# A change to a kernel

A Trainium2 kernel in raw Bass. Each change is traced through the code before it is run; then its result is given, and at the end why.

## The inputs

The reference program's inputs, by name, type and shape:

~~~text
x: float32 [8192, 128]
adj: float32 [8192, 8192]
L0_gnn_weight: float32 [128, 128]
L1_gnn_W_msg: float32 [128, 128]
L1_gnn_b_msg: float32 [128]
L1_gnn_W_ih: float32 [384, 128]
L1_gnn_W_hh: float32 [384, 128]
L1_gnn_b_ih: float32 [384]
L1_gnn_b_hh: float32 [384]
~~~

## The kernel

This version passes the check below. Parts that the changes do not touch are left out, as marked.

~~~python
import concourse.bass as bass
from concourse import mybir
from contextlib import ExitStack
def gnn_resnorm_kernel(nc, adj_blocks, x_t, x, w0, wmsg_t, b_msg, wih_t, whh_t, b_ih, b_hh, out):
    f32, f32r = mybir.dt.float32, mybir.dt.float32r
    ALU, ACT = mybir.AluOpType, mybir.ActivationFunctionType
    D = 128
    N = x.shape[0]
    W = 512
    NT = N // W
    KC = W // 128
    LN_EPS, DEG_EPS = 1e-5, 1e-6
    NP, NU, WP = N // 1024, 32, 1024
# ... lines 14 to 25 left out
        mult = stage_products(P)
# ... lines 27 to 52 left out
    assert sorted(R for R, _ in groups[:NP]) == list(range(NP))
# ... lines 54 to 101 left out
        begin, _, kind, of = min(ready)
# ... lines 103 to 148 left out
    rows2 = [i for i in range(NT - 1, -1, -1) if i not in whole]
    rows3 = [10, 2, 12, 0, 11, 1, 14, 7, 3, 4, 15, 6, 8, 5, 9, 13]
    T2 = [(i, k) for i in rows2 for k in range(NT - 1, -1, -1) if not early(i, k)]
    N2 = len(T2)
# ... lines 153 to 155 left out
    NN = len(T2)
    end3 = {i: max(n for n in range(N2, NN) if T2[n][0] == i) for i in rows3}
    start3 = {i: min(n for n in range(N2, NN) if T2[n][0] == i) for i in rows3}
    gru_at, g = {}, -100
    for i in rows3:
# ... lines 161 to 168 stand in the diff
    def normed_row(n, d):
        return next((i for i in rows2 if end2[i] + d == n), None)
    def gru_row(n, d):
        return next((i for i in rows3[:-1] if gru_at[i] + d == n), None)
    def half(h):
        return slice(h * HW, (h + 1) * HW)
# ... lines 175 to 189 left out
    NHI = 3
    x_rows = x.rearrange("(t p) f -> p t f", p=128)
    out_rows = out.rearrange("(t p) f -> p t f", p=128)
    ctx = ExitStack()
    with ctx:
        def sb(name, shape, dt=f32, at=ctx):
            return at.enter_context(nc.sbuf_tensor(name, shape, dt))
        def sem(name):
            return ctx.enter_context(nc.semaphore(name))
# ... lines 199 to 201 left out
        x1s = sb("x1s", [128, N // 128, 2, D], f32r)
        with ExitStack() as s:
            pool3 = sb("pool3", [128, 3, KC * W], at=s)
        hi = sb("hi", [128, NHI, KC, W], f32r)
        with ExitStack() as s:
            feat0 = sb("feat0", [128, N // 128, D], at=s)
        tall = sb("tall", [128, W])
        xin = sb("xin", [128, 2, KC, D])
# ... lines 210 to 222 stand in the diff
        with ExitStack() as s:
            colsum = sb("colsum", [128, 2, WP], at=s)
# ... lines 225 to 237 stand in the diff
            return feat0[:, R * WP // 128:(R + 1) * WP // 128, :].rearrange("p c d -> p (c d)")
        stats = sb("stats", [128, 2, KC, 6])
        mv = sb("mv", [128, 2, KC, 2])
        var = sb("var", [128, 2, KC, 1])
        rstd = sb("rstd", [128, 2, KC, 1])
        dege = sb("dege", [128, WP // 128])
        dinv = sb("dinv", [128, N // 128])
        mhalf = sb("mhalf", [128, WP // 128])
# ... lines 246 to 257 stand in the diff
        bmsg_s = sb("bmsg_s", [128, 1])
# ... lines 259 to 272 stand in the diff
            if s < 12:
                return kept[:, s - 4]
            if s < 15:
# ... lines 276 to 281 left out
        def group_bank(g, h):
            return bank[(g + len(groups)) % 2 * 2 + h]
        def low(n):
            s = slot_of2[n]
            return lo[:, s] if s < 4 else more_lo[:, s - 15]
        slot_in = [sem(f"slot_in{s}") for s in range(17)]
# ... lines 288 to 294 stand in the diff
            sem("sum_done"), sem("csum_ready"), sem("deg_done"), sem("deg_ready"), sem("dinv_ready"))
        supp_done, feat0_ready, prod_done, evicted, seeded, half_done, last_out = (
            sem("supp_done"), sem("feat0_ready"), sem("prod_done"), sem("evicted"), sem("seeded"),
            sem("half_done"), sem("last_out"))
        hi_ready, lo_ready, tile_done = sem("hi_ready"), sem("lo_ready"), sem("tile_done")
        first_done, tall_ready, turned = sem("first_done"), sem("tall_ready"), sem("turned")
        own_ready = sem("own_ready")
        y_ready, stats_ready, var_ready, veps_ready, rstd_ready = (
# ... lines 303 to 318 stand in the diff
        @block.sync
        def _(sp):
            def load(s, i, k):
                P, Q, rows = i // 2, k // 2, (i % 2) * W
                for h in range(2):
                    src = adj_blocks[P * 8 + (P - Q) % 8, 2 * (k % 2) + h, :, :, rows:rows + W]
                    sp.dma_start(raw(s)[:, 2 * h:2 * h + 2, :], src).then_inc(slot_in[s], 16)
# ... lines 326 to 355 left out
        def _(pe):
# ... lines 357 to 371 left out
            def product(P, j):
# ... lines 373 to 382 left out
                for u in range(2):
                    for h in range(2):
                        mm = pe.matmul(group_bank(g, h)[:, :], feat0[:, j * 2 + u, :],
# ... lines 386 to 388 left out
                mm.then_inc(prod_done, 1)
            def add_self(P, g, begins):
                for c in range(WP // 128):
                    pe.matmul(group_bank(g, c // KC)[:, c % KC * 128:(c % KC + 1) * 128],
                              feat0[:, P * WP // 128 + c, :], ident[:, :],
# ... lines 394 to 401 stand in the diff
                    pe.wait_ge(slot_in[slot_of1[n]], loads1[n] * 16)
                for u in range(2):
                    mm = pe.matmul(group_bank(g, h)[:, :], feat0[:, j * 2 + u, :],
                                   unit(slot_of1[n])[:, u, h * W:(h + 1) * W], start=False,
                                   stop=j == 4 * P + 3 and u == 1, skip_group_check=True)
                if h == 0:
                    mm.then_inc(prod_done, 1)
                elif j == 4 * P + 3:
                    mm.then_inc(half_done, 1)
# ... lines 411 to 464 left out
            def turn(i):
# ... lines 466 to 468 left out
                else:
                    pe.wait_ge(tall_ready, rows2.index(i) + 1)
                if q >= 2:
                    pe.wait_ge(y_ready, q - 1)
                for c in range(KC):
                    of = part[:, i * W + c * 128:i * W + (c + 1) * 128] if i in whole else tall[:, c * 128:(c + 1) * 128]
                    mm = pe.transpose(tr[q % 2][:, c * D:(c + 1) * D], of, ident[:, :])
# ... lines 476 to 525 stand in the diff
                if h == 1:
                    pe.wait_ge(agg_ready, G)
                for c in range(KC):
                    ah, al = hi[:, n % NHI, c, half(h)], low(n)[:, c, half(h)]
                    fh, fl = x1s[:, k * KC + c, 0, :], x1s[:, k * KC + c, 1, :]
                    pe.matmul(acc[:, half(h)], fh, ah, start=h == 1 and n == NN - 2 and c == 0, stop=False,
                              skip_group_check=True)
                    pe.matmul(acc[:, half(h)], fh, al, start=False, stop=False, skip_group_check=True)
                    mm = pe.matmul(acc[:, half(h)], fl, ah, start=False, stop=n == NN - 1 and c == KC - 1,
# ... lines 535 to 571 stand in the diff
            layer0(0)
            turn(whole[0])
            layer0(1)
            layer1(0)
            for n in range(1, NN - 2):
# ... lines 577 to 587 left out
                if i is not None:
                    msg_step(i)
                i = gru_row(n, 5)
                if i is not None:
                    h_step(i)
# ... lines 593 to 601 stand in the diff
            last_tile(NN - 1, 0)
            last_h(0)
            last_msg(0)
            last_h(1)
            last_tile(NN - 2, 1)
# ... lines 607 to 619 stand in the diff
                act.activation(dege[:, :], p_deg[:, 0:WP // 128], ACT.Copy, bias=DEG_EPS).then_inc(deg_ready, 1)
                act.wait_ge(supp_done, P + 1)
                act.wait_ge(dinv_ready, P + 1)
                for c in range(WP // 128):
                    ins = act.activation(feat0[:, t0 + c, :], p_supp[c // KC][:, (c % KC) * D:(c % KC + 1) * D], ACT.Copy,
                                         scale=dinv[:, t0 + c:t0 + c + 1])
                ins.then_inc(feat0_ready, 1)
            def leave(t):
# ... lines 628 to 632 left out
                for h in range(2):
                    i = 2 * R + h
                    ins = act.activation(part[:, i * W:(i + 1) * W], group_bank(g, h)[:, :], ACT.Copy)
# ... lines 636 to 665 left out
            def x1_hi(i):
                q = norm_no[i]
                act.wait_ge(x1_ready, q + 1)
                act.activation(x1s[:, i * KC:(i + 1) * KC, 0, :], y[:, q % 2], ACT.Copy).then_inc(x1_hi_ready, 1)
            def spill(i):
                j = rows2.index(i)
                act.wait_ge(tile_done, end2[i] + 1)
                act.wait_ge(tall_ready, j + 1)
# ... lines 674 to 723 stand in the diff
            hi_tile(2)
            x1_hi(whole[1])
            hi_f0(2)
            x1_hi(whole[0])
            for n in range(3, NN):
# ... lines 729 to 731 left out
                if i is not None:
                    spill(i)
                i = normed_row(n, 5)
                if i is not None:
                    x1_hi(i)
                if n == N2 // 4:
# ... lines 738 to 743 stand in the diff
                    msg_step(i)
                i = gru_row(n, 9)
                if i is not None:
                    rz_step(i)
# ... lines 748 to 753 stand in the diff
            last_n(0)
            last_relu(1)
            last_rz(1)
            last_n(1)
        @block.vector
        def _(dve):
# ... lines 760 to 767 stand in the diff
            folds = 0
            for P in range(NP):
                own = [t for t in stage_units(P) if t[0] == P]
                for R, j in stage_units(P):
                    n = at1[(R, j)]
                    of = unit(slot_of1[n])
# ... lines 774 to 776 left out
                    if (R, j) == own[0]:
# ... lines 778 to 781 left out
                        else:
                            dve.tensor_tensor(colsum[:, 0, :], row_sums(P), of[:, 0, :], ALU.add)
                            dve.tensor_copy(colsum[:, 1, :], of[:, 1, :]).then_inc(sum_done, 1)
                    elif R == P:
                        dve.tensor_tensor(cs, cs, slot(slot_of1[n]), ALU.add).then_inc(sum_done, 1)
                    elif j == 0:
                        dve.tensor_tensor(row_sums(R), of[:, 0, :], of[:, 1, :], ALU.add).then_inc(sum_done, 1)
                    else:
                        dve.tensor_tensor(row_sums(R), row_sums(R), of[:, 0, :], ALU.add).then_inc(fold_done, 1)
                        folds += 1
                        dve.wait_ge(fold_done, folds)
                        dve.tensor_tensor(row_sums(R), row_sums(R), of[:, 1, :], ALU.add).then_inc(sum_done, 1)
                    if n == row_ends[P]:
# ... lines 795 to 805 stand in the diff
                ins = dve.tensor_tensor(flat(low(n)), flat(raw(slot_of2[n])), flat(hi[:, n % NHI]).bitcast(f32),
                                        ALU.subtract)
                if n < N2:
                    ins = dve.tensor_tensor(f0[:, n % 2, :, 1, :], feat0[:, k * KC:(k + 1) * KC, :],
                                            f0[:, n % 2, :, 0, :].bitcast(f32), ALU.subtract)
                ins.then_inc(lo_ready, 1)
            def norm_stats(at, src):
                for c in range(KC):
                    ins = dve.bn_stats(stats[:, at % 2, c, :], src(c))
                ins.then_inc(stats_ready, 1)
                dve.wait_ge(stats_ready, at + 1)
                for c in range(KC):
                    ins = dve.bn_aggr(mv[:, at % 2, c, :], stats[:, at % 2, c, :])
                ins.then_inc(var_ready, 1)
            def normalize(at, src, dst):
                dve.wait_ge(rstd_ready, at + 1)
                for c in range(KC):
                    ins = dve.tensor_scalar(dst(c), src(c), mv[:, at % 2, c, 0:1], rstd[:, at % 2, c, :],
                                            ALU.subtract, ALU.mult)
                return ins
# ... lines 826 to 862 left out
            def agg_step(i):
                g = gru_no[i]
                acc = acc1[(len(rows2) + g) % 2]
                dve.wait_ge(tile_done, end3[i] + 1)
                if g:
                    dve.wait_ge(msg_done, g)
                if i in whole:
                    ins = dve.tensor_copy(tall[:, :], acc[:, :])
                else:
                    dve.wait_ge(spilled, rows2.index(i) + 1)
                    ins = dve.tensor_tensor(tall[:, :], part[:, i * W:(i + 1) * W], acc[:, :], ALU.add)
# ... lines 874 to 885 stand in the diff
                dve.tensor_tensor(msgl[:, :], msgt[:, :], msgh[:, :].bitcast(f32), ALU.subtract).then_inc(msg_split, 1)
            def npre_step(i):
                g = gru_no[i]
# ... lines 889 to 919 stand in the diff
                    dve.wait_ge(half_done, 1)
                else:
                    dve.wait_ge(prod_done, len(products))
                rows = part[:, (2 * groups[g][0] + h) * W:(2 * groups[g][0] + h + 1) * W]
                dve.tensor_copy(rows, group_bank(g, h)[:, :]).then_inc(last_out, 1)
            def last_sum():
                i, acc = last_row, acc1[(len(rows2) + G) % 2]
                dve.wait_ge(halves_done, 1)
                dve.wait_ge(msg_done, G)
                dve.wait_ge(spilled, rows2.index(i) + 1)
                dve.tensor_tensor(tall[:, half(0)], part[:, i * W:i * W + HW], acc[:, half(0)], ALU.add).then_inc(agg_ready, 1)
                dve.tensor_tensor(tall[:, half(1)], part[:, i * W + HW:(i + 1) * W], acc[:, half(1)], ALU.add)\
                   .then_inc(half_sum, 1)
            def last_sum2():
                dve.wait_ge(halves_done, 2)
                dve.wait_ge(half_sum, 1)
                dve.tensor_tensor(tall[:, half(1)], tall[:, half(1)], acc1[(len(rows2) + G + 1) % 2][:, half(1)], ALU.add)\
                   .then_inc(agg_ready, 1)
            def last_lo(h):
                dve.wait_ge(msg_ready, 2 * G + 2 + 2 * h)
# ... lines 940 to 976 stand in the diff
            split_lo(1)
            own_step(whole[1])
# ... lines 979 to 983 left out
            x1_step(whole[1])
            x1_lo(whole[1])
# ... lines 986 to 994 stand in the diff
                    if i // 2 >= SELF_PANELS:
                        own_step(i)
                i = normed_row(n, 3)
                if i is not None:
# ... lines 999 to 1003 left out
                if i is not None:
                    x1_lo(i)
                i = gru_row(n, 3)
                if i is not None:
                    agg_step(i)
                if n == N2 // 4:
                    split_weights()
                i = gru_row(n, 5)
                if i is not None:
                    x1t_lo(i)
                i = gru_row(n, 7)
                if i is not None:
                    msg_lo(i)
                i = gru_row(n, 9)
                if i is not None:
                    npre_step(i)
                i = gru_row(n, 11)
                if i is not None:
# ... lines 1022 to 1035 stand in the diff
            last_newt(0)
            last_lo(1)
            last_norm(0)
# ... lines 1039 to 1042 left out
        def _(pool):
            pool.memset(ident[:, :], 0.0).then_inc(consts, 1)
# ... lines 1045 to 1052 left out
            def load_rows(q):
# ... lines 1054 to 1058 left out
                pool.dma_start(xin[:, q % 2], x_rows[:, i * KC:(i + 1) * KC, :]).then_inc(xin_in[q % 2], 16)
            def deviation(at):
                pool.wait_ge(var_ready, at + 1)
                pool.tensor_tensor(var[:, at % 2], mv[:, at % 2, :, 1:2], eps_ln[:, :, :], ALU.add).then_inc(veps_ready, 1)
                pool.wait_ge(veps_ready, at + 1)
                pool.tensor_tensor(rstd[:, at % 2], var[:, at % 2], mhalf[:, 0:KC].rearrange("p (c o) -> p c o", o=1), ALU.pow)\
                    .then_inc(rstd_ready, 1)
            load_rows(0)
            load_rows(1)
            for q in range(NT):
# ... lines 1069 to 1075 stand in the diff
            for h in range(2):
                at, own = NT + G, slice(2 * h, 2 * h + 2)
                pool.wait_ge(var_ready, at + 1 + h)
                pool.tensor_tensor(var[:, at % 2, own], mv[:, at % 2, own, 1:2], eps_ln[:, own, :], ALU.add).then_inc(veps_ready, 1)
                pool.wait_ge(veps_ready, at + 1 + h)
                pool.tensor_tensor(rstd[:, at % 2, own], var[:, at % 2, own],
                                   mhalf[:, 0:2].rearrange("p (c o) -> p c o", o=1), ALU.pow).then_inc(rstd_ready, 1)
            pool.wait_ge(stored[0], NT // 2 * 16)
            pool.wait_ge(stored[1], (NT // 2 - 1) * 16)
def kernel(x, adj, L0_gnn_weight, L1_gnn_W_msg, L1_gnn_b_msg, L1_gnn_W_ih, L1_gnn_W_hh, L1_gnn_b_ih, L1_gnn_b_hh):
# ... lines 1086 to 1088 left out
    W, NP, D = 1024, 8, 128
# ... lines 1090 to 1113 left out
~~~

## The check

Each version is built for the chip and then run in the instruction-level simulator with its race detector on. The run must end, and the outputs must be finite and agree with the reference within bounds. A version can fail by a data race, a semaphore race, a deadlock, NaN or inf, wrong values, a read of memory that it has not written, or a refusal by the build. The simulator fills memory that was never written with NaN and refuses most reads of bytes that still belong to an earlier tile.

## Change 1, to the kernel above

~~~diff
--- before.py
+++ after.py
@@ -161,8 +161,7 @@
         g = max(end3[i], g + 9)
         gru_at[i] = g
     last_row, G, HW = rows3[-1], NT - 1, W // 2
-    TAIL = gru_at[rows3[-2]] + 17 - NN
-    assert end3[last_row] == NN - 1 and last_row in rows2 and gru_at[rows3[-2]] + 11 <= NN - 4
+    assert end3[last_row] == NN - 1 and last_row in rows2 and gru_at[rows3[-2]] + 14 < NN
     norm_rows = whole[::-1] + rows2
     norm_no = {i: q for q, i in enumerate(norm_rows)}
     gru_no = {i: q for q, i in enumerate(rows3)}
@@ -210,13 +209,12 @@
         with ExitStack() as s:
             more = sb("more", [128, 2, KC * W], at=s)
         more_lo = sb("more_lo", [128, 2, KC, W], f32r)
-        x1t = sb("x1t", [128, W])
+        sb("free", [128, W])
         x1th = sb("x1th", [128, W], f32r)
         with ExitStack() as s:
             msgt = sb("msgt", [128, W], at=s)
         msgl = sb("msgl", [128, W], f32r)
-        gr = sb("gr", [128, W])
-        gz = sb("gz", [128, W])
+        rz = sb("rz", [128, KC, 2, D])
         with ExitStack() as s:
             ring = sb("ring", [128, 4, KC * W], at=s)
         lo = sb("lo", [128, 4, KC, W], f32r)
@@ -225,13 +223,13 @@
             xt = sb("xt", [128, WP], at=s)
         with ExitStack() as s:
             f0 = sb("f0", [128, 2, KC, 2, D], f32r, at=s)
-        gn = sb("gn", [128, W])
-        newt = sb("newt", [128, W])
+        gn = sb("gn", [128, KC, D])
+        newt = sb("newt", [128, KC, D])
         x1tl = sb("x1tl", [128, W], f32r)
         msgh = sb("msgh", [128, W], f32r)
         wihh_s = sb("wihh_s", [128, 3 * D], f32r)
         whhh_s = sb("whhh_s", [128, 3 * D], f32r)
-        sb("gap", [128, 2 * D])
+        wihl_s = sb("wihl_s", [128, 3 * D], f32r)
         y = sb("y", [128, 2, KC, D])
         csum = y[:, :, :, :].rearrange("p a c d -> p (a c d)")
         def row_sums(R):
@@ -246,12 +244,10 @@
         eps_ln = sb("eps_ln", [128, KC, 1])
         ones = sb("ones", [128, 1])
         ident = sb("ident", [128, 128])
-        identr = sb("identr", [128, 128], f32r)
         w0_s = sb("w0_s", [128, D])
         wmsg_s = sb("wmsg_s", [128, D])
-        with ExitStack() as s:
-            wih_s = sb("wih_s", [128, 3 * D], at=s)
-        wihl_s = sb("wihl_s", [128, 3 * D], f32r)
+        wih_s = sb("wih_s", [128, 3 * D])
+        bias4 = sb("bias4", [128, 4, D])
         with ExitStack() as s:
             whh_s = sb("whh_s", [128, 3 * D], at=s)
         whhl_s = sb("whhl_s", [128, 3 * D], f32r)
@@ -259,14 +255,19 @@
         bih_s = sb("bih_s", [128, 3])
         bhh_s = sb("bhh_s", [128, 3])
         brz = sb("brz", [128, 2])
-        weights = [(w0_s[:, :], w0), (wmsg_s[:, :], wmsg_t), (wih_s[:, :], wih_t), (whh_s[:, :], whh_t),
-                   (bmsg_s[:, :], b_msg), (bih_s[:, :], b_ih), (bhh_s[:, :], b_hh)]
+        weights = [(wmsg_s[:, :], wmsg_t), (wih_s[:, :], wih_t), (whh_s[:, :], whh_t)]
+        biases = [(bih_s[:, :], b_ih), (bhh_s[:, :], b_hh), (bmsg_s[:, :], b_msg)]
         NW = len(weights)
-        bank = [ctx.enter_context(nc.psum_tensor(f"bank{i}", [128, W], f32)) for i in range(8)]
+        bank = [ctx.enter_context(nc.psum_tensor(f"bank{i}", [128, W], f32)) for i in range(2)]
+        quad = ctx.enter_context(nc.psum_tensor("quad", [128, KC, W], f32))
+        bank += [quad[:, c, :] for c in range(KC)]
+        bank += [ctx.enter_context(nc.psum_tensor(f"bank{i}", [128, W], f32)) for i in (6, 7)]
         p_supp, p_deg = (bank[4], bank[5]), bank[7]
         acc0, acc1, tr = (bank[0], bank[7]), (bank[6], bank[1]), (bank[4], bank[5])
-        p_x, p_rows, p_r, p_z, p_in, p_hn = bank[4], bank[5], bank[0], bank[7], bank[2], bank[3]
-        p_rz2, p_n2, p_msg2 = (bank[0], bank[7]), (bank[2], bank[3]), (bank[4], bank[5])
+        p_x, p_msg = bank[0], bank[7]
+        g_in, g_rz, g_hn = quad[:, :, 0:D], quad[:, :, D:3 * D], quad[:, :, 3 * D:4 * D]
+        g_hidden, g_input = slice(D, 4 * D), slice(0, 3 * D)
+        last_msg_bank = (bank[7], bank[0])
         def slot(s):
             if s < 4:
                 return ring[:, s]
@@ -288,7 +289,7 @@
         xt_in = sem("xt_in")
         xin_in = [sem(f"xin_in{s}") for s in range(2)]
         stored = [sem(f"stored{s}") for s in range(2)]
-        weights_in = sem("weights_in")
+        w0_in, biases_in, weights_in = sem("w0_in"), sem("biases_in"), sem("weights_in")
         consts, zeroed = sem("consts"), sem("zeroed")
         fold_done, brz_ready = sem("fold_done"), sem("brz_ready")
         sum_done, csum_ready, deg_done, deg_ready, dinv_ready = (
@@ -303,16 +304,18 @@
             sem("y_ready"), sem("stats_ready"), sem("var_ready"), sem("veps_ready"), sem("rstd_ready"))
         x1_ready, x1_hi_ready, x1_whole, spilled = (
             sem("x1_ready"), sem("x1_hi_ready"), sem("x1_whole"), sem("spilled"))
-        agg_ready, x1t_done, x1t_ready, x1t_split = (
-            sem("agg_ready"), sem("x1t_done"), sem("x1t_ready"), sem("x1t_split"))
-        w_hi_ready, w_split, h_done = sem("w_hi_ready"), sem("w_split"), sem("h_done")
+        agg_ready, xsum_ready, x1t_done, x1t_ready, x1t_split = (
+            sem("agg_ready"), sem("xsum_ready"), sem("x1t_done"), sem("x1t_ready"), sem("x1t_split"))
+        w_hi_ready, w_split, diag_ready, bias_done, bias_ready = (
+            sem("w_hi_ready"), sem("w_split"), sem("diag_ready"), sem("bias_done"), sem("bias_ready"))
+        gates_seeded, h_done = sem("gates_seeded"), sem("h_done")
         msg_done, msg_ready, msg_split, gates_done, rz_ready = (
             sem("msg_done"), sem("msg_ready"), sem("msg_split"), sem("gates_done"), sem("rz_ready"))
         nmul_done, npre_ready, n_ready = sem("nmul_done"), sem("npre_ready"), sem("n_ready")
-        diff_done, new_ready, rows_done = sem("diff_done"), sem("new_ready"), sem("rows_done")
+        diff_done, new_ready = sem("diff_done"), sem("new_ready")
         out_ready = sem("out_ready")
-        halves_done, half_sum, last_u, last_new, last_stored = (
-            sem("halves_done"), sem("half_sum"), sem("last_u"), sem("last_new"), sem("last_stored"))
+        halves_done, half_sum, last_u, last_stored = (
+            sem("halves_done"), sem("half_sum"), sem("last_u"), sem("last_stored"))
         def group_left(eng, g):
             eng.wait_ge(evicted, g + 1)
         block = ctx.enter_context(nc.Block())
@@ -394,8 +397,11 @@
                               start=begins and g < NP and c % KC == 0, stop=False, skip_group_check=True)
             pe.wait_ge(consts, 2)
             pe.wait_ge(zeroed, 3)
-            pe.wait_ge(weights_in, NW * 16)
+            pe.wait_ge(w0_in, 16)
             support(0)
+            pe.wait_ge(diag_ready, 2)
+            pe.matmul(bank[6][:, :], y[:, 1, 0, :], y[:, 0, :, :].rearrange("p q d -> p (q d)"), start=True, stop=True)\
+              .then_inc(bias_done, 1)
             def half_product(P, j, h):
                 n, g = at1[(P, j)], group_of[(P, j)]
                 if h == 1:
@@ -476,50 +482,38 @@
                 mm.then_inc(turned, 1)
             def x1t_step(i):
                 g = gru_no[i]
-                if g == 0:
-                    pe.wait_ge(y_ready, NT)
-                else:
-                    pe.wait_ge(msg_ready, 2 * g)
+                pe.wait_ge(xsum_ready, g + 1)
+                if g:
+                    pe.wait_ge(x1t_split, g)
                 for c in range(KC):
-                    pe.matmul(p_x[:, c * 128:(c + 1) * 128], x1s[:, i * KC + c, 0, :], identr[:, :], start=True, stop=False,
-                              skip_group_check=True)
-                    mm = pe.matmul(p_x[:, c * 128:(c + 1) * 128], x1s[:, i * KC + c, 1, :], identr[:, :], start=False,
-                                   stop=True, skip_group_check=True)
+                    mm = pe.transpose(p_x[:, c * 128:(c + 1) * 128], xin[:, g % 2, c, :], ident[:, :])
                 mm.then_inc(x1t_done, 1)
             def msg_step(i):
                 g = gru_no[i]
                 pe.wait_ge(agg_ready, g + 1)
-                pe.wait_ge(x1t_ready, g + 1)
-                pe.matmul(p_x[:, :], wmsg_s[:, :], tall[:, :], start=True, stop=True).then_inc(msg_done, 1)
-            def gate(acc, wh, wl, q, xh, xl, start, stop):
-                cols = slice(q * D, (q + 1) * D)
-                pe.matmul(acc[:, :], wh[:, cols], xh, start=start, stop=False, skip_group_check=True)
-                pe.matmul(acc[:, :], wh[:, cols], xl, start=False, stop=False, skip_group_check=True)
-                return pe.matmul(acc[:, :], wl[:, cols], xh, start=False, stop=stop, skip_group_check=True)
+                if g:
+                    pe.wait_ge(msg_ready, 2 * g)
+                pe.matmul(p_msg[:, :], wmsg_s[:, :], tall[:, :], start=True, stop=True).then_inc(msg_done, 1)
+            def gates(c, cols, xh, xl, wh, wl, stop):
+                of = slice(c * 128, (c + 1) * 128)
+                pe.matmul(quad[:, c, cols], xh[:, of], wh[:, :], start=False, stop=False, skip_group_check=True)
+                pe.matmul(quad[:, c, cols], xl[:, of], wh[:, :], start=False, stop=False, skip_group_check=True)
+                return pe.matmul(quad[:, c, cols], xh[:, of], wl[:, :], start=False, stop=stop, skip_group_check=True)
             def h_step(i):
                 g = gru_no[i]
                 pe.wait_ge(x1t_split, g + 1)
-                if g:
-                    pe.wait_ge(npre_ready, g)
-                else:
+                pe.wait_ge(gates_seeded, g + 1)
+                if g == 0:
                     pe.wait_ge(w_split, 1)
-                gate(p_r, whhh_s, whhl_s, 0, x1th[:, :], x1tl[:, :], True, False)
-                gate(p_z, whhh_s, whhl_s, 1, x1th[:, :], x1tl[:, :], True, False)
-                gate(p_hn, whhh_s, whhl_s, 2, x1th[:, :], x1tl[:, :], True, True).then_inc(h_done, 1)
+                for c in range(KC):
+                    mm = gates(c, g_hidden, x1th, x1tl, whhh_s, whhl_s, False)
+                mm.then_inc(h_done, 1)
             def gates_step(i):
                 g = gru_no[i]
                 pe.wait_ge(msg_split, g + 1)
-                gate(p_r, wihh_s, wihl_s, 0, msgh[:, :], msgl[:, :], False, True)
-                gate(p_z, wihh_s, wihl_s, 1, msgh[:, :], msgl[:, :], False, True)
-                gate(p_in, wihh_s, wihl_s, 2, msgh[:, :], msgl[:, :], True, True).then_inc(gates_done, 1)
-            def rows_step(i):
-                g = gru_no[i]
-                pe.wait_ge(new_ready, g + 1)
-                if g:
-                    pe.wait_ge(out_ready, g)
                 for c in range(KC):
-                    mm = pe.transpose(p_rows[:, c * D:(c + 1) * D], newt[:, c * 128:(c + 1) * 128], ident[:, :])
-                mm.then_inc(rows_done, 1)
+                    mm = gates(c, g_input, msgh, msgl, wihh_s, wihl_s, True)
+                mm.then_inc(gates_done, 1)
             def last_tile(n, h):
                 acc, k = acc1[(len(rows2) + G + h) % 2], T2[n][1]
                 pe.wait_ge(lo_ready, n + 1)
@@ -535,37 +529,24 @@
                                    skip_group_check=True)
                 if n == NN - 1:
                     mm.then_inc(halves_done, 1)
-            def half_gate(out, wh, wl, q, xh, xl, start, stop):
-                cols = slice(q * D, (q + 1) * D)
-                pe.matmul(out, wh[:, cols], xh, start=start, stop=False, skip_group_check=True)
-                pe.matmul(out, wh[:, cols], xl, start=False, stop=False, skip_group_check=True)
-                return pe.matmul(out, wl[:, cols], xh, start=False, stop=stop, skip_group_check=True)
             def last_h(h):
-                xh, xl = x1th[:, half(h)], x1tl[:, half(h)]
                 pe.wait_ge(x1t_split, G + 1)
-                pe.wait_ge(npre_ready, G)
-                half_gate(p_rz2[h][:, half(0)], whhh_s, whhl_s, 0, xh, xl, True, False)
-                half_gate(p_rz2[h][:, half(1)], whhh_s, whhl_s, 1, xh, xl, False, False)
-                half_gate(p_n2[h][:, half(1)], whhh_s, whhl_s, 2, xh, xl, True, False)
+                pe.wait_ge(gates_seeded, G + 1)
+                for c in (2 * h, 2 * h + 1):
+                    gates(c, g_hidden, x1th, x1tl, whhh_s, whhl_s, False)
             def last_msg(h):
                 pe.wait_ge(agg_ready, G + 1 + h)
                 if h == 0:
-                    pe.wait_ge(x1t_ready, G + 1)
+                    pe.wait_ge(msg_ready, 2 * G)
                 else:
-                    pe.wait_ge(out_ready, G)
-                pe.matmul(p_msg2[h][:, half(0)], wmsg_s[:, :], tall[:, half(h)], start=True, stop=True).then_inc(msg_done, 1)
+                    pe.wait_ge(x1t_split, G + 1)
+                pe.matmul(last_msg_bank[h][:, half(0)], wmsg_s[:, :], tall[:, half(h)], start=True, stop=True)\
+                  .then_inc(msg_done, 1)
             def last_gates(h):
-                mh, ml = msgh[:, half(h)], msgl[:, half(h)]
                 pe.wait_ge(msg_split, G + 1 + h)
-                half_gate(p_rz2[h][:, half(0)], wihh_s, wihl_s, 0, mh, ml, False, True)
-                half_gate(p_rz2[h][:, half(1)], wihh_s, wihl_s, 1, mh, ml, False, True)
-                half_gate(p_n2[h][:, half(0)], wihh_s, wihl_s, 2, mh, ml, False, True).then_inc(gates_done, 1)
-            def last_rows(h):
-                pe.wait_ge(last_new, h + 1)
-                for c in range(2):
-                    mm = pe.transpose(p_msg2[h][:, c * D:(c + 1) * D], newt[:, h * HW + c * 128:h * HW + (c + 1) * 128],
-                                      ident[:, :])
-                mm.then_inc(rows_done, 1)
+                for c in (2 * h, 2 * h + 1):
+                    mm = gates(c, g_input, msgh, msgl, wihh_s, wihl_s, True)
+                mm.then_inc(gates_done, 1)
             turn(whole[1])
             for R, j in burst[last][2:]:
                 half_product(R, j, 0)
@@ -593,9 +574,6 @@
                 i = gru_row(n, 6)
                 if i is not None:
                     gates_step(i)
-                i = gru_row(n, 11)
-                if i is not None:
-                    rows_step(i)
                 if n == NN - 4:
                     x1t_step(last_row)
             last_tile(NN - 2, 0)
@@ -607,13 +585,14 @@
             last_gates(0)
             last_tile(NN - 1, 1)
             last_msg(1)
-            last_rows(0)
             last_gates(1)
-            last_rows(1)
         @block.scalar
         def _(act):
-            for dst, src in weights:
-                act.dma_start(dst, src).then_inc(weights_in, 16)
+            act.dma_start(w0_s[:, :], w0).then_inc(w0_in, 16)
+            for dst, src in biases:
+                act.dma_start(dst, src).then_inc(biases_in, 16)
+            act.wait_ge(bias_done, 1)
+            act.activation(bias4[:, :, :].rearrange("p q d -> p (q d)"), bank[6][:, :], ACT.Copy).then_inc(bias_ready, 1)
             def feature(P):
                 t0 = P * WP // 128
                 act.wait_ge(deg_done, P + 1)
@@ -674,50 +653,65 @@
                 act.activation(part[:, i * W:(i + 1) * W], acc1[j % 2][:, :], ACT.Copy).then_inc(spilled, 1)
             def split_weights():
                 act.wait_ge(weights_in, NW * 16)
-                act.activation(wihh_s[:, :], wih_s[:, :], ACT.Copy)
-                act.activation(whhh_s[:, :], whh_s[:, :], ACT.Copy).then_inc(w_hi_ready, 1)
+                act.activation(wihh_s[:, 0:D], wih_s[:, 2 * D:3 * D], ACT.Copy)
+                act.activation(wihh_s[:, D:2 * D], wih_s[:, 0:D], ACT.Copy)
+                act.activation(wihh_s[:, 2 * D:3 * D], wih_s[:, D:2 * D], ACT.Copy, scale=-1.0)
+                act.activation(whhh_s[:, 0:D], whh_s[:, 0:D], ACT.Copy)
+                act.activation(whhh_s[:, D:2 * D], whh_s[:, D:2 * D], ACT.Copy, scale=-1.0)
+                act.activation(whhh_s[:, 2 * D:3 * D], whh_s[:, 2 * D:3 * D], ACT.Copy).then_inc(w_hi_ready, 1)
             def x1t_step(i):
                 g = gru_no[i]
                 act.wait_ge(x1t_done, g + 1)
                 if g:
-                    act.wait_ge(new_ready, g)
                     act.wait_ge(h_done, g)
-                act.activation(x1t[:, :], p_x[:, :], ACT.Copy)
                 act.activation(x1th[:, :], p_x[:, :], ACT.Copy).then_inc(x1t_ready, 1)
+            def seed_gates(i):
+                g = gru_no[i]
+                if g == 0:
+                    act.wait_ge(y_ready, NT)
+                    act.wait_ge(bias_ready, 1)
+                else:
+                    act.wait_ge(npre_ready, g)
+                for c in range(KC):
+                    ins = act.activation(quad[:, c, :], bias4[:, :, :].rearrange("p q d -> p (q d)"), ACT.Copy)
+                ins.then_inc(gates_seeded, 1)
             def msg_step(i):
                 g = gru_no[i]
                 act.wait_ge(msg_done, g + 1)
                 if g:
                     act.wait_ge(gates_done, g)
-                act.activation(msgt[:, :], p_x[:, :], ACT.Relu, bias=bmsg_s[:, 0:1]).then_inc(msg_ready, 1)
-                act.activation(msgh[:, :], p_x[:, :], ACT.Relu, bias=bmsg_s[:, 0:1]).then_inc(msg_ready, 1)
+                act.activation(msgt[:, :], p_msg[:, :], ACT.Relu, bias=bmsg_s[:, 0:1]).then_inc(msg_ready, 1)
+                act.activation(msgh[:, :], p_msg[:, :], ACT.Relu, bias=bmsg_s[:, 0:1]).then_inc(msg_ready, 1)
             def rz_step(i):
-                act.wait_ge(brz_ready, 1)
                 act.wait_ge(gates_done, gru_no[i] + 1)
-                act.activation(gr[:, :], p_r[:, :], ACT.Sigmoid, bias=brz[:, 0:1])
-                act.activation(gz[:, :], p_z[:, :], ACT.Sigmoid, bias=brz[:, 1:2], scale=-1.0).then_inc(rz_ready, 1)
+                act.activation(rz[:, :, :, :].rearrange("p c q d -> p c (q d)"), g_rz, ACT.Sigmoid).then_inc(rz_ready, 1)
             def n_step(i):
                 act.wait_ge(npre_ready, gru_no[i] + 1)
-                act.activation(gn[:, :], gn[:, :], ACT.Tanh, bias=bih_s[:, 2:3]).then_inc(n_ready, 1)
+                act.activation(gn[:, :, :], gn[:, :, :], ACT.Tanh).then_inc(n_ready, 1)
             def last_relu(h):
                 act.wait_ge(msg_done, G + 1 + h)
                 act.wait_ge(gates_done, G)
-                act.activation(msgt[:, half(h)], p_msg2[h][:, half(0)], ACT.Relu, bias=bmsg_s[:, 0:1]).then_inc(msg_ready, 1)
-                act.activation(msgh[:, half(h)], p_msg2[h][:, half(0)], ACT.Relu, bias=bmsg_s[:, 0:1]).then_inc(msg_ready, 1)
+                act.activation(msgt[:, half(h)], last_msg_bank[h][:, half(0)], ACT.Relu, bias=bmsg_s[:, 0:1])\
+                   .then_inc(msg_ready, 1)
+                act.activation(msgh[:, half(h)], last_msg_bank[h][:, half(0)], ACT.Relu, bias=bmsg_s[:, 0:1])\
+                   .then_inc(msg_ready, 1)
             def last_rz(h):
+                own = slice(2 * h, 2 * h + 2)
                 act.wait_ge(gates_done, G + 1 + h)
-                act.activation(gr[:, half(h)], p_rz2[h][:, half(0)], ACT.Sigmoid, bias=brz[:, 0:1]).then_inc(rz_ready, 1)
-                act.activation(gz[:, half(h)], p_rz2[h][:, half(1)], ACT.Sigmoid, bias=brz[:, 1:2], scale=-1.0)\
+                act.activation(rz[:, own, :, :].rearrange("p c q d -> p c (q d)"), g_rz[:, own, :], ACT.Sigmoid)\
                    .then_inc(rz_ready, 1)
             def last_n(h):
+                own = slice(2 * h, 2 * h + 2)
                 act.wait_ge(npre_ready, G + 1 + h)
-                act.activation(gn[:, half(h)], gn[:, half(h)], ACT.Tanh, bias=bih_s[:, 2:3]).then_inc(n_ready, 1)
+                act.activation(gn[:, own, :], gn[:, own, :], ACT.Tanh).then_inc(n_ready, 1)
             for P in range(NP):
                 for t in before_degrees[P]:
                     leave(t)
                 feature(P)
                 for t in after_degrees[P] + burst[P]:
                     leave(t)
+            for dst, src in weights:
+                act.dma_start(dst, src).then_inc(weights_in, 16)
             for n in range(2):
                 hi_tile(n)
                 hi_f0(n)
@@ -738,6 +732,7 @@
                     split_weights()
                 i = gru_row(n, 5)
                 if i is not None:
+                    seed_gates(i)
                     x1t_step(i)
                 i = gru_row(n, 7)
                 if i is not None:
@@ -748,6 +743,8 @@
                 i = gru_row(n, 11)
                 if i is not None:
                     n_step(i)
+                if n == NN - 3:
+                    seed_gates(last_row)
             x1t_step(last_row)
             last_relu(0)
             last_rz(0)
@@ -760,8 +757,16 @@
             dve.memset(ones[:, :], 1.0).then_inc(zeroed, 1)
             dve.memset(mhalf[:, :], -0.5).then_inc(zeroed, 1)
             dve.memset(eps_ln[:, :, :], LN_EPS).then_inc(zeroed, 1)
+            dve.wait_ge(biases_in, 48)
             dve.wait_ge(consts, 2)
-            dve.tensor_copy(identr[:, :], ident[:, :])
+            dve.tensor_tensor(brz[:, 0:1], bih_s[:, 0:1], bhh_s[:, 0:1], ALU.add)
+            dve.scalar_tensor_tensor(brz[:, 1:2], bih_s[:, 1:2], -1.0, bhh_s[:, 1:2], ALU.mult, ALU.subtract)\
+               .then_inc(brz_ready, 1)
+            dve.memset(y[:, 1, 0, :], 1.0).then_inc(diag_ready, 1)
+            dve.wait_ge(brz_ready, 1)
+            for q, b in enumerate((bih_s[:, 2:3], brz[:, 0:1], brz[:, 1:2], bhh_s[:, 2:3])):
+                ins = dve.tensor_scalar(y[:, 0, q, :], ident[:, :], b, 1.0, ALU.mult, ALU.mult)
+            ins.then_inc(diag_ready, 1)
             def flat(tile):
                 return tile.rearrange("p c r -> p (c r)")
             cs = flat(colsum[:, :, :])
@@ -795,11 +800,9 @@
                         dve.wait_ge(sum_done, n + 1)
                         if P:
                             dve.wait_ge(deg_done, P)
+                        else:
+                            dve.wait_ge(bias_done, 1)
                         dve.tensor_tensor(csum, colsum[:, 0, :], colsum[:, 1, :], ALU.add).then_inc(csum_ready, 1)
-            dve.wait_ge(weights_in, NW * 16)
-            dve.tensor_tensor(brz[:, 0:1], bih_s[:, 0:1], bhh_s[:, 0:1], ALU.add)
-            dve.scalar_tensor_tensor(brz[:, 1:2], bih_s[:, 1:2], -1.0, bhh_s[:, 1:2], ALU.mult, ALU.subtract)\
-               .then_inc(brz_ready, 1)
             def split_lo(n):
                 i, k = T2[n]
                 dve.wait_ge(hi_ready, n + 1)
@@ -874,12 +877,19 @@
                 ins.then_inc(agg_ready, 1)
             def split_weights():
                 dve.wait_ge(w_hi_ready, 1)
-                dve.tensor_tensor(wihl_s[:, :], wih_s[:, :], wihh_s[:, :].bitcast(f32), ALU.subtract)
-                dve.tensor_tensor(whhl_s[:, :], whh_s[:, :], whhh_s[:, :].bitcast(f32), ALU.subtract).then_inc(w_split, 1)
+                dve.tensor_tensor(wihl_s[:, 0:D], wih_s[:, 2 * D:3 * D], wihh_s[:, 0:D].bitcast(f32), ALU.subtract)
+                dve.tensor_tensor(wihl_s[:, D:2 * D], wih_s[:, 0:D], wihh_s[:, D:2 * D].bitcast(f32), ALU.subtract)
+                dve.scalar_tensor_tensor(wihl_s[:, 2 * D:3 * D], wih_s[:, D:2 * D], -1.0, wihh_s[:, 2 * D:3 * D].bitcast(f32),
+                                         ALU.mult, ALU.subtract)
+                dve.tensor_tensor(whhl_s[:, 0:D], whh_s[:, 0:D], whhh_s[:, 0:D].bitcast(f32), ALU.subtract)
+                dve.scalar_tensor_tensor(whhl_s[:, D:2 * D], whh_s[:, D:2 * D], -1.0, whhh_s[:, D:2 * D].bitcast(f32),
+                                         ALU.mult, ALU.subtract)
+                dve.tensor_tensor(whhl_s[:, 2 * D:3 * D], whh_s[:, 2 * D:3 * D], whhh_s[:, 2 * D:3 * D].bitcast(f32),
+                                  ALU.subtract).then_inc(w_split, 1)
             def x1t_lo(i):
                 g = gru_no[i]
                 dve.wait_ge(x1t_ready, g + 1)
-                dve.tensor_tensor(x1tl[:, :], x1t[:, :], x1th[:, :].bitcast(f32), ALU.subtract).then_inc(x1t_split, 1)
+                dve.tensor_tensor(x1tl[:, :], p_x[:, :], x1th[:, :].bitcast(f32), ALU.subtract).then_inc(x1t_split, 1)
             def msg_lo(i):
                 g = gru_no[i]
                 dve.wait_ge(msg_ready, 2 * g + 2)
@@ -889,31 +899,29 @@
                 dve.wait_ge(rz_ready, g + 1)
                 if g:
                     dve.wait_ge(diff_done, 2 * g)
-                dve.scalar_tensor_tensor(gn[:, :], p_hn[:, :], bhh_s[:, 2:3], gr[:, :], ALU.add, ALU.mult)\
-                   .then_inc(nmul_done, 1)
+                dve.tensor_tensor(gn[:, :, :], g_hn, rz[:, :, 0, :], ALU.mult).then_inc(nmul_done, 1)
                 dve.wait_ge(nmul_done, g + 1)
-                dve.tensor_tensor(gn[:, :], gn[:, :], p_in[:, :], ALU.add).then_inc(npre_ready, 1)
+                dve.tensor_tensor(gn[:, :, :], gn[:, :, :], g_in, ALU.add).then_inc(npre_ready, 1)
             def new_step(i):
                 g = gru_no[i]
-                h = x1t[:, :]
+                h = xin[:, g % 2]
                 dve.wait_ge(n_ready, g + 1)
                 if g:
-                    dve.wait_ge(rows_done, g)
-                dve.tensor_tensor(newt[:, :], h, gn[:, :], ALU.subtract).then_inc(diff_done, 1)
+                    dve.wait_ge(out_ready, g)
+                dve.tensor_tensor(newt[:, :, :], h, gn[:, :, :], ALU.subtract).then_inc(diff_done, 1)
                 dve.wait_ge(diff_done, 2 * g + 1)
-                dve.tensor_tensor(newt[:, :], newt[:, :], gz[:, :], ALU.mult).then_inc(diff_done, 1)
+                dve.tensor_tensor(newt[:, :, :], newt[:, :, :], rz[:, :, 1, :], ALU.mult).then_inc(diff_done, 1)
                 dve.wait_ge(diff_done, 2 * g + 2)
-                dve.scalar_tensor_tensor(newt[:, :], h, 2.0, newt[:, :], ALU.mult, ALU.subtract).then_inc(new_ready, 1)
+                dve.scalar_tensor_tensor(newt[:, :, :], h, 2.0, newt[:, :, :], ALU.mult, ALU.subtract).then_inc(new_ready, 1)
             def out_stats(i):
                 g = gru_no[i]
-                dve.wait_ge(rows_done, g + 1)
-                norm_stats(NT + g, lambda c: p_rows[:, c * D:(c + 1) * D])
+                dve.wait_ge(new_ready, g + 1)
+                norm_stats(NT + g, lambda c: newt[:, c, :])
             def out_step(i):
                 g = gru_no[i]
                 if g >= 2:
                     dve.wait_ge(stored[g % 2], (g // 2) * 16)
-                normalize(NT + g, lambda c: p_rows[:, c * D:(c + 1) * D], lambda c: y[:, g % 2, c, :])\
-                    .then_inc(out_ready, 1)
+                normalize(NT + g, lambda c: newt[:, c, :], lambda c: y[:, g % 2, c, :]).then_inc(out_ready, 1)
             def half_out(h):
                 g = len(groups) - 1
                 if h == 1:
@@ -940,37 +948,36 @@
                 dve.tensor_tensor(msgl[:, half(h)], msgt[:, half(h)], msgh[:, half(h)].bitcast(f32), ALU.subtract)\
                    .then_inc(msg_split, 1)
             def last_npre(h):
-                dve.wait_ge(rz_ready, G + 1 + 2 * h)
+                own = slice(2 * h, 2 * h + 2)
+                dve.wait_ge(rz_ready, G + 1 + h)
                 dve.wait_ge(diff_done, 2 * G)
-                dve.scalar_tensor_tensor(gn[:, half(h)], p_n2[h][:, half(1)], bhh_s[:, 2:3], gr[:, half(h)], ALU.add, ALU.mult)\
-                   .then_inc(nmul_done, 1)
+                dve.tensor_tensor(gn[:, own, :], g_hn[:, own, :], rz[:, own, 0, :], ALU.mult).then_inc(nmul_done, 1)
                 dve.wait_ge(nmul_done, G + 1 + h)
-                dve.tensor_tensor(gn[:, half(h)], gn[:, half(h)], p_n2[h][:, half(0)], ALU.add).then_inc(npre_ready, 1)
-                dve.wait_ge(rz_ready, G + 2 + 2 * h)
-                dve.wait_ge(rows_done, G)
-                dve.scalar_tensor_tensor(newt[:, half(h)], gz[:, half(h)], -2.0, x1t[:, half(h)], ALU.add, ALU.mult)\
+                dve.tensor_tensor(gn[:, own, :], gn[:, own, :], g_in[:, own, :], ALU.add).then_inc(npre_ready, 1)
+                dve.wait_ge(out_ready, G)
+                dve.scalar_tensor_tensor(newt[:, own, :], rz[:, own, 1, :], -2.0, xin[:, G % 2, own, :], ALU.add, ALU.mult)\
                    .then_inc(last_u, 1)
             def last_newt(h):
+                own = slice(2 * h, 2 * h + 2)
                 dve.wait_ge(n_ready, G + 1 + h)
-                dve.tensor_tensor(gn[:, half(h)], gn[:, half(h)], gz[:, half(h)], ALU.mult).then_inc(diff_done, 1)
+                dve.tensor_tensor(gn[:, own, :], gn[:, own, :], rz[:, own, 1, :], ALU.mult).then_inc(diff_done, 1)
                 dve.wait_ge(last_u, h + 1)
                 dve.wait_ge(diff_done, 2 * G + 1 + h)
-                dve.tensor_tensor(newt[:, half(h)], gn[:, half(h)], newt[:, half(h)], ALU.subtract).then_inc(last_new, 1)
+                dve.tensor_tensor(newt[:, own, :], gn[:, own, :], newt[:, own, :], ALU.subtract).then_inc(new_ready, 1)
             def last_norm(h):
                 at = NT + G
-                dve.wait_ge(rows_done, G + 1 + h)
-                for c in range(2):
-                    ins = dve.bn_stats(stats[:, at % 2, 2 * h + c, :], p_msg2[h][:, c * D:(c + 1) * D])
+                dve.wait_ge(new_ready, G + 1 + h)
+                for c in (2 * h, 2 * h + 1):
+                    ins = dve.bn_stats(stats[:, at % 2, c, :], newt[:, c, :])
                 ins.then_inc(stats_ready, 1)
                 dve.wait_ge(stats_ready, at + 1 + h)
-                for c in range(2):
-                    ins = dve.bn_aggr(mv[:, at % 2, 2 * h + c, :], stats[:, at % 2, 2 * h + c, :])
+                for c in (2 * h, 2 * h + 1):
+                    ins = dve.bn_aggr(mv[:, at % 2, c, :], stats[:, at % 2, c, :])
                 ins.then_inc(var_ready, 1)
                 dve.wait_ge(rstd_ready, at + 1 + h)
                 dve.wait_ge(stored[G % 2], (G // 2) * 16)
-                for c in range(2):
-                    ins = dve.tensor_scalar(y[:, G % 2, 2 * h + c, :], p_msg2[h][:, c * D:(c + 1) * D],
-                                            mv[:, at % 2, 2 * h + c, 0:1], rstd[:, at % 2, 2 * h + c, :],
+                for c in (2 * h, 2 * h + 1):
+                    ins = dve.tensor_scalar(y[:, G % 2, c, :], newt[:, c, :], mv[:, at % 2, c, 0:1], rstd[:, at % 2, c, :],
                                             ALU.subtract, ALU.mult)
                 ins.then_inc(out_ready, 1)
             split_lo(0)
@@ -986,9 +993,8 @@
             row_step(whole[0])
             x1_step(whole[0])
             x1_lo(whole[0])
-            for n in range(2, NN + TAIL):
-                if n < NN:
-                    split_lo(n)
+            for n in range(2, NN):
+                split_lo(n)
                 i = normed_row(n, 2)
                 if i is not None:
                     tall_step(i)
@@ -1022,14 +1028,13 @@
                     new_step(i)
                 if n == NN - 1:
                     x1t_lo(last_row)
+                i = gru_row(n, 12)
+                if i is not None:
+                    out_stats(i)
                 i = gru_row(n, 14)
                 if i is not None:
-                    out_stats(i)
-                if n == NN:
-                    last_sum()
-                i = gru_row(n, 16)
-                if i is not None:
                     out_step(i)
+            last_sum()
             last_lo(0)
             last_npre(0)
             last_sum2()
@@ -1069,7 +1074,20 @@
                 deviation(q)
                 if q + 2 < NT:
                     load_rows(q + 2)
+            def xsum(g):
+                i = rows3[g]
+                if g < 2:
+                    pool.wait_ge(x1_whole, NT)
+                else:
+                    pool.wait_ge(x1t_done, g - 1)
+                    pool.wait_ge(new_ready, g - 1)
+                pool.tensor_tensor(xin[:, g % 2], x1s[:, i * KC:(i + 1) * KC, 0, :].bitcast(f32),
+                                   x1s[:, i * KC:(i + 1) * KC, 1, :].bitcast(f32), ALU.add).then_inc(xsum_ready, 1)
+            xsum(0)
+            xsum(1)
             for g, i in enumerate(rows3[:-1]):
+                if 1 <= g < NT - 1:
+                    xsum(g + 1)
                 deviation(NT + g)
                 pool.wait_ge(out_ready, g + 1)
                 pool.dma_start(out_rows[:, i * KC:(i + 1) * KC, :], y[:, g % 2]).then_inc(stored[g % 2], 16)
~~~

### Trace

1. The diff, hunk by hunk.
- `TAIL` goes, and the assert on `gru_at` becomes `+ 14 < NN`.
- SBUF: `x1t` becomes `free`; `gr`/`gz` become `rz`; `gn`/`newt` become row-major; `gap` becomes `wihl_s`; `identr` goes; `wih_s` becomes permanent; `bias4` is new.
- PSUM: `quad` spans banks 2..5, and `p_x` is bank 0, `p_msg` bank 7.
- Semaphores: `w0_in`, `biases_in`, `diag_ready`, `bias_done`, `bias_ready`, `gates_seeded` and `xsum_ready` are new; `rows_done` and `last_new` go.
- PE: a bias matmul into bank 6, `x1t_step` by transposes of `xin`, and gates per chunk with `start=False`.
- ACT: `bias4` copy, permuted and negated weights, `seed_gates`, a single sigmoid.
- DVE: diagonals in `y`, new low parts, row-major GRU, statistics from `newt`.
- Pool: `xsum` into `xin`.

2. Does SBUF still fit? With N = 8192, and the hidden lines 199-201 taken as `part` (32768) and `kept` under `x1s` (65536):
- `hi` 24576, the region from `tall` to `rz` 32768 (the size of `feat0`), `ring`/`lo` 32768.
- From `gn` to `wihl_s`: 4 * 2048 + 3 * 1536 = 12800. `y` 4096.
- Statistics and small constants 660; `ident`, `w0_s`, `wmsg_s` 1536; `wih_s`, `bias4`, `whh_s` 5120; small biases 36.

The sum is 212664 bytes. Rounding the small tensors up to 32 adds about 136, giving 212800. The limit is about 208 KiB, so it fits narrowly if the hidden sizes are as assumed.

3. Overlays. `colsum` plus `xt` take 12288 bytes, and `wihl_s` covers 11264..12800, so `y` starts past `xt`. `rz` has the size of `gr` plus `gz`. `whhl_s` still lies on `whh_s`, and each subtraction uses the same columns in source and destination, so nothing is overwritten before it is read. `wihl_s` is permuted, and is now apart from `wih_s`.

4. Is the bias row right, and ordered? DVE waits `biases_in` 48 (three DMAs, full total), writes ones into `y[:, 1, 0]`, then waits `brz_ready` 1 and writes four diagonals into `y[:, 0]`. PE waits `diag_ready` 2; ones.T @ diag gives the bias in every row, as [n input, r, -z, n hidden]. ACT copies bank 6 on `bias_done`. DVE reuses `y` as `csum` only after `wait_ge(bias_done, 1)` at P = 0. ACT waits for PE, PE for `support(0)`, whose body is left out; no visible line makes that need ACT, apart from `w0_in`, which is issued earlier.

5. `wmsg_s` loses its direct wait on PE. For g = 0, PE waits `agg_ready` 1. DVE reaches `agg_step` after its `split_weights`, which waits `w_hi_ready`, and ACT signals that after `weights_in` 48. The chain covers it. `bmsg_s` is covered by `bias_done`, which follows DVE's 48.

6. Do the column layouts agree? `wihh_s` holds n, r, -z for columns 0:3D, and `whhh_s` r, -z, n for D:4D. The negated low part is -w - hi. `rz[..., 0, :]` is r and `rz[..., 1, :]` is 1 - z. newt = 2h - (h - n)(1 - z), as before. Each matmul has 384 columns inside one bank. The layout holds.

7. `xin` reuse. `xsum(0)` and `xsum(1)` wait `x1_whole` 16. `xsum(2)` waits `x1t_done` 1 and `new_ready` 1, so row 0 has been transposed and consumed. In general `xsum(g)` waits g - 1, exactly freeing slot g % 2. The loop ends at g = 14 with `xsum(15)`, the last row. Pool at g = 14 needs `new_ready` 14, which depends on deviations already issued, so no cycle appears.

8. Banks 0 and 7. PE writes `p_x` for g after `x1t_split` g, which follows both ACT's and DVE's reads. `p_msg` waits `msg_ready` 2g. The last half message goes to bank 0 after `x1t_split` 16. Those are ordered.

9. Quad reuse. `seed_gates` g waits `npre_ready` g, DVE's last read of the previous row. The last seed, at n = NN - 3, needs `npre_ready` 15; the row before has `gru_at` + 9 at most NN - 6. `last_rz` and `last_npre` use `rz_ready` 16 and 17, matching one increment per half. No race is found here.

10. Does a seed in quad survive matmuls with `start=False`? ACT writes `bias4` into each `quad[:, c, :]`. The Trainium skill's PSUM page says that ScalarE writes neither set nor clear the written bits: a matmul without `first_mm` adds only where the bit is set and overwrites where it is clear. So the bits left in banks 2..5 before g = 0 decide.

11. Banks 2 and 3 (c = 0, 1). Their last users are layer-0 groups; the products write all 512 columns with `group_bank(g, h)[:, :]`, so every column's bit is set. The seed is added to.

12. Banks 4 and 5 (c = 2, 3). Their last users are the turns: `pe.transpose(tr[q % 2][:, c * D:(c + 1) * D], of, ident[:, :])` for c = 0..3, sixteen turns in all, both parities. `x1t_step` no longer uses bank 4. A transpose called with no flag is a matmul that begins its own group, so each clears the bits of the whole 2 KiB bank and sets only its 128 columns. After c = 3 of the last turn in each bank, only columns 384:512 are set. That reading rests on the default flag of `transpose`, which no printed line gives.

13. Following g = 0, bank 4. The seed fills columns 0:512. `h_step`'s first matmul covers D:4D with `start=False`: columns 128:384 have clear bits and are overwritten, so the r and -z biases vanish; 384:512 accumulates and keeps its bias. The next two hidden matmuls add correctly. `gates_step` on 0:3D overwrites 0:128, losing the input n bias, and adds onto 128:384. Bank 5 does the same. So chunks 2 and 3 of `rows3[0]` = row 10, 256 nodes, lack three of four biases.

14. Does g = 1 repeat it? Nothing clears quad after that; all 512 columns are set, so rows 1..15 of the order, the last halves included, come out right. The fault is confined to 256 of 8192 rows and stays finite. It shows if the biases in the check are not zero, and the hi/lo splitting throughout suggests tight bounds.

15. Weighing. Ordering, layouts and deadlock all close on printed lines; the space total is close but fits. The one fault met is the seed over clear bits in banks 4 and 5, deterministic if `transpose` starts a group. It would raise no error, only differ in value. The forecast is wrong values; the remaining doubt is over zero biases and the transpose's flag.

Verdict before the run: it gives wrong values (chance of passing: 40 in 100).

### Result

The version passed the check.

## Why change 1 passed

A near version failed with a data race:

~~~text
RaceCondition: Single-core race (core 0)
WRITE(gn) without proper synchronization with prior op READ(f0) which is PE instruction #1409, but this WRITE is only synchronized with PE instructions through #1372.
Prior Instruction I-3196 :  PE Matmult wait:S[lo_ready]>=27 out=[dt.float32@bank0_set:[[512, 128], [1, 512]]] in=[dt.float32r@hi_set+4096:[[6144, 128], [1, 512]], dt.float32r@f0_set:[[2048, 128], [1, 128]]] start_tensor_calc=False stop_tensor_calc=False tile_size=(128, 128) tile_position=(0, 0) 
Current Instruction I-10958 : DVE Memset out=[dt.float32@gn_set:[[512, 128], [1, 128]]] mode=Const constant=1065353216  update:S[diag_ready]++1
~~~

From that version to this one (the hunks that bear on the fault; 9 others are left out):

~~~diff
--- before.py
+++ after.py
@@ -403,4 +400,7 @@
             pe.wait_ge(w0_in, 16)
             support(0)
+            pe.wait_ge(diag_ready, 2)
+            pe.matmul(bank[6][:, :], y[:, 1, 0, :], y[:, 0, :, :].rearrange("p q d -> p (q d)"), start=True, stop=True)\
+              .then_inc(bias_done, 1)
             def half_product(P, j, h):
                 n, g = at1[(P, j)], group_of[(P, j)]
@@ -481,8 +481,4 @@
                     mm = pe.transpose(tr[q % 2][:, c * D:(c + 1) * D], of, ident[:, :])
                 mm.then_inc(turned, 1)
-            def spread_biases():
-                pe.wait_ge(diag_ready, 2)
-                pe.matmul(bank[2][:, :], gn[:, 0, :], newt[:, :, :].rearrange("p q d -> p (q d)"), start=True, stop=True)\
-                  .then_inc(bias_done, 1)
             def x1t_step(i):
                 g = gru_no[i]
@@ -579,6 +575,4 @@
                 if i is not None:
                     gates_step(i)
-                if n == N2 // 4 + 4:
-                    spread_biases()
                 if n == NN - 4:
                     x1t_step(last_row)
@@ -766,6 +758,14 @@
             dve.memset(mhalf[:, :], -0.5).then_inc(zeroed, 1)
             dve.memset(eps_ln[:, :, :], LN_EPS).then_inc(zeroed, 1)
+            dve.wait_ge(biases_in, 48)
             dve.wait_ge(consts, 2)
-            dve.tensor_copy(identr[:, :], ident[:, :])
+            dve.tensor_tensor(brz[:, 0:1], bih_s[:, 0:1], bhh_s[:, 0:1], ALU.add)
+            dve.scalar_tensor_tensor(brz[:, 1:2], bih_s[:, 1:2], -1.0, bhh_s[:, 1:2], ALU.mult, ALU.subtract)\
+               .then_inc(brz_ready, 1)
+            dve.memset(y[:, 1, 0, :], 1.0).then_inc(diag_ready, 1)
+            dve.wait_ge(brz_ready, 1)
+            for q, b in enumerate((bih_s[:, 2:3], brz[:, 0:1], brz[:, 1:2], bhh_s[:, 2:3])):
+                ins = dve.tensor_scalar(y[:, 0, q, :], ident[:, :], b, 1.0, ALU.mult, ALU.mult)
+            ins.then_inc(diag_ready, 1)
             def flat(tile):
                 return tile.rearrange("p c r -> p (c r)")
@@ -801,4 +801,6 @@
                         if P:
                             dve.wait_ge(deg_done, P)
+                        else:
+                            dve.wait_ge(bias_done, 1)
                         dve.tensor_tensor(csum, colsum[:, 0, :], colsum[:, 1, :], ALU.add).then_inc(csum_ready, 1)
             def split_lo(n):
@@ -885,13 +887,4 @@
                 dve.tensor_tensor(whhl_s[:, 2 * D:3 * D], whh_s[:, 2 * D:3 * D], whhh_s[:, 2 * D:3 * D].bitcast(f32),
                                   ALU.subtract).then_inc(w_split, 1)
-            def lay_biases():
-                dve.tensor_tensor(brz[:, 0:1], bih_s[:, 0:1], bhh_s[:, 0:1], ALU.add)
-                dve.scalar_tensor_tensor(brz[:, 1:2], bih_s[:, 1:2], -1.0, bhh_s[:, 1:2], ALU.mult, ALU.subtract)\
-                   .then_inc(brz_ready, 1)
-                dve.memset(gn[:, 0, :], 1.0).then_inc(diag_ready, 1)
-                dve.wait_ge(brz_ready, 1)
-                for q, b in enumerate((bih_s[:, 2:3], brz[:, 0:1], brz[:, 1:2], bhh_s[:, 2:3])):
-                    ins = dve.tensor_scalar(newt[:, q, :], ident[:, :], b, 1.0, ALU.mult, ALU.mult)
-                ins.then_inc(diag_ready, 1)
             def x1t_lo(i):
                 g = gru_no[i]
@@ -1023,5 +1015,4 @@
                 if n == N2 // 4:
                     split_weights()
-                    lay_biases()
                 i = gru_row(n, 5)
                 if i is not None:
~~~

The place that broke in the near version was the scratch for the bias diagonals. In the near version `lay_biases` wrote ones with `dve.memset(gn[:, 0, :], 1.0)` and the diagonals into `newt`, in the middle of the tile loop. `gn`, `newt`, `x1tl` and `msgh` fill the 8192 bytes of `f0`, which PE still reads. The message names that pair: the DVE Memset of `gn` against a PE Matmult reading `f0`, with DVE synchronized with PE only through #1372 and the read at #1409.

Here the scratch is `y[:, 1, 0, :]` and `y[:, 0, q, :]`, outside the `f0` overlay and written first. PE waits `diag_ready` 2. The next printed writer of those bytes is `csum`, held at P = 0 by `dve.wait_ge(bias_done, 1)`. Bank 6 reaches `bias4` through `act.wait_ge(bias_done, 1)`.

The rule, from the message: a write needs a wait covering another engine's last read of the same bytes, whatever name they carry.

The pass does not clear the nonzero PSUM seed. The PSUM page allows only a zero seed on trn2 unless the written bits are known. Either `transpose` leaves the other columns' bits set in the simulator, or the tested biases leave the loss within the bounds. No run says which.

The trace in hindsight. Step 12 was the basis for the verdict: "A transpose called with no flag is a matmul that begins its own group". The PSUM page gives flag-independent clearing only to transposes of 1- or 2-byte elements; these are fp32, and the default flag is not printed. Step 13 follows only if that flag begins a group, and step 14 adds the condition that the biases are not zero, also unprinted. The forecast needs both; the pass shows that at least one fails in this check, or that the loss stays within bounds. Steps 12, 14 and 15 themselves named these two open premises, while every ordering closed, yet the verdict rested on them. Whether the passing version has this fault on a chip is open, not run.

Step 4 did close the real risk. Step 3 placed `y` past `xt` but never said that `gn` and `newt` lie on `f0`, the reason the scratch raced in the near version. Step 8 omitted first use: banks 0 and 7 were `acc0`, and `xsum_ready` after `x1_whole` NT orders `p_x` behind it. The counts in steps 2, 7 and 9 hold as recounted.

To carry over. When one-off setup borrows a buffer, list every tensor overlaid on those bytes and find the wait that covers its last reader and the one that guards the next writer. For a nonzero ScalarE seed in PSUM, establish the written bits of every column before forecasting either way.
